# Re-split of the expert runs, deeper load and store rings, zero fills moved to the sync queue in pieces, and SBUF reclaimed by aliasing

A Trainium2 kernel in raw Bass, reviewed for correctness before it was run.

## The reference

~~~python
import numpy as np
import jax
import jax.numpy as jnp
def _softmax(x, axis=-1):
    return jax.nn.softmax(x, axis=axis)
def _gelu(x):
    return jax.nn.gelu(x, approximate=True)
def _silu(x):
    return jax.nn.silu(x)
def _sigmoid(x):
    return jax.nn.sigmoid(x)
def _layernorm(x, axis=-1, eps=1e-05):
    m = jnp.mean(x, axis=axis, keepdims=True)
    v = jnp.var(x, axis=axis, keepdims=True)
    return (x - m) / jnp.sqrt(v + eps)
def _scatter_add(tgt, idx, src, axis=0):
    return tgt.at[idx].add(src)
def _segment_sum(src, seg, n):
    return jax.ops.segment_sum(src, seg, n)
kernel_name = 'mk_macaron_d1_jaxref_r8_cd50b3'
def setup_inputs(seed: int=0):
    np.random.seed(seed)
    _w = jnp.asarray
    def _L0_attn_setup():
        import jax, jax.numpy as jnp
        import numpy as np
        B, S, D = (4, 256, 128)
        def _wkv(k, v, time_decay, u):
            w = -jnp.exp(time_decay)
            b, s, d = k.shape
            aa = jnp.zeros((b, d), k.dtype)
            bb = jnp.zeros((b, d), k.dtype)
            pp = jnp.full((b, d), -1e+30, k.dtype)
            def step(carry, kv):
                aa, bb, pp = carry
                kk, vv = kv
                ww = u + kk
                p = jnp.maximum(pp, ww)
                e1 = jnp.exp(pp - p)
                e2 = jnp.exp(ww - p)
                out = (e1 * aa + e2 * vv) / (e1 * bb + e2)
                ww2 = w + pp
                p2 = jnp.maximum(ww2, kk)
                e1b = jnp.exp(ww2 - p2)
                e2b = jnp.exp(kk - p2)
                return ((e1b * aa + e2b * vv, e1b * bb + e2b, p2), out)
            _, outs = jax.lax.scan(step, (aa, bb, pp), (k.transpose(1, 0, 2), v.transpose(1, 0, 2)))
            return outs.transpose(1, 0, 2)
        key = jax.random.key(seed)
        ks = jax.random.split(key, 10)
        s = 0.02
        return {'x': jax.random.normal(ks[0], (B, S, D), jnp.float32), 'time_mix_k': jax.random.uniform(ks[1], (1, 1, D), jnp.float32), 'time_mix_v': jax.random.uniform(ks[2], (1, 1, D), jnp.float32), 'time_mix_r': jax.random.uniform(ks[3], (1, 1, D), jnp.float32), 'time_decay': jax.random.normal(ks[4], (D,), jnp.float32) * 0.1, 'time_first': jax.random.normal(ks[5], (D,), jnp.float32) * 0.1, 'Wk': jax.random.normal(ks[6], (D, D), jnp.float32) * s, 'Wv': jax.random.normal(ks[7], (D, D), jnp.float32) * s, 'Wr': jax.random.normal(ks[8], (D, D), jnp.float32) * s, 'Wo': jax.random.normal(ks[9], (D, D), jnp.float32) * s}
    _L0_attn_in = _L0_attn_setup()
    def _L0_ffn_setup():
        import jax, jax.numpy as jnp
        import numpy as np
        TOP_K = 2
        key = jax.random.key(seed)
        ks = jax.random.split(key, 5)
        B, T, D, F, E = (4, 256, 128, 512, 8)
        s = 0.02
        return {'x': jax.random.normal(ks[0], (B, T, D), jnp.float32), 'gate_w': jax.random.normal(ks[1], (D, E), jnp.float32) * s, 'w1': jax.random.normal(ks[2], (E, D, F), jnp.float32) * s, 'w3': jax.random.normal(ks[3], (E, D, F), jnp.float32) * s, 'w2': jax.random.normal(ks[4], (E, F, D), jnp.float32) * s}
    _L0_ffn_in = _L0_ffn_setup()
    _d = {'L0_attn_x': _L0_attn_in['x'], 'L0_attn_time_mix_k': _L0_attn_in['time_mix_k'], 'L0_attn_time_mix_v': _L0_attn_in['time_mix_v'], 'L0_attn_time_mix_r': _L0_attn_in['time_mix_r'], 'L0_attn_time_decay': _L0_attn_in['time_decay'], 'L0_attn_time_first': _L0_attn_in['time_first'], 'L0_attn_Wk': _L0_attn_in['Wk'], 'L0_attn_Wv': _L0_attn_in['Wv'], 'L0_attn_Wr': _L0_attn_in['Wr'], 'L0_attn_Wo': _L0_attn_in['Wo'], 'L0_ffn_gate_w': _L0_ffn_in['gate_w'], 'L0_ffn_w1': _L0_ffn_in['w1'], 'L0_ffn_w3': _L0_ffn_in['w3'], 'L0_ffn_w2': _L0_ffn_in['w2']}
    _x0 = _d['L0_attn_x']
    _d['L0_attn_x'] = jax.random.normal(jax.random.fold_in(jax.random.key(seed), 1), (8, 512, 128), dtype=_x0.dtype)
    del _x0
    return _d
def reference(L0_attn_x, L0_attn_time_mix_k, L0_attn_time_mix_v, L0_attn_time_mix_r, L0_attn_time_decay, L0_attn_time_first, L0_attn_Wk, L0_attn_Wv, L0_attn_Wr, L0_attn_Wo, L0_ffn_gate_w, L0_ffn_w1, L0_ffn_w3, L0_ffn_w2):
    def _L0_attn_ref(x, time_mix_k, time_mix_v, time_mix_r, time_decay, time_first, Wk, Wv, Wr, Wo):
        import jax, jax.numpy as jnp
        import numpy as np
        B, S, D = (4, 256, 128)
        def _wkv(k, v, time_decay, u):
            w = -jnp.exp(time_decay)
            b, s, d = k.shape
            aa = jnp.zeros((b, d), k.dtype)
            bb = jnp.zeros((b, d), k.dtype)
            pp = jnp.full((b, d), -1e+30, k.dtype)
            def step(carry, kv):
                aa, bb, pp = carry
                kk, vv = kv
                ww = u + kk
                p = jnp.maximum(pp, ww)
                e1 = jnp.exp(pp - p)
                e2 = jnp.exp(ww - p)
                out = (e1 * aa + e2 * vv) / (e1 * bb + e2)
                ww2 = w + pp
                p2 = jnp.maximum(ww2, kk)
                e1b = jnp.exp(ww2 - p2)
                e2b = jnp.exp(kk - p2)
                return ((e1b * aa + e2b * vv, e1b * bb + e2b, p2), out)
            _, outs = jax.lax.scan(step, (aa, bb, pp), (k.transpose(1, 0, 2), v.transpose(1, 0, 2)))
            return outs.transpose(1, 0, 2)
        shifted = jnp.concatenate([jnp.zeros_like(x[:, :1, :]), x[:, :-1, :]], axis=1)
        xk = x * time_mix_k + shifted * (1.0 - time_mix_k)
        xv = x * time_mix_v + shifted * (1.0 - time_mix_v)
        xr = x * time_mix_r + shifted * (1.0 - time_mix_r)
        k = jnp.einsum('bsd,ed->bse', xk, Wk)
        v = jnp.einsum('bsd,ed->bse', xv, Wv)
        r = jax.nn.sigmoid(jnp.einsum('bsd,ed->bse', xr, Wr))
        wkv = _wkv(k, v, time_decay, time_first)
        out = jnp.einsum('bsd,ed->bse', r * wkv, Wo)
        return out
    def _L0_ffn_ref(x, gate_w, w1, w3, w2):
        import jax, jax.numpy as jnp
        import numpy as np
        TOP_K = 2
        logits = jnp.einsum('btd,de->bte', x, gate_w)
        probs = jax.nn.softmax(logits, axis=-1)
        expert_weights, expert_indices = jax.lax.top_k(probs, TOP_K)
        expert_weights = expert_weights / expert_weights.sum(-1, keepdims=True)
        E = w1.shape[0]
        out = jnp.zeros_like(x)
        for i in range(E):
            wi = jnp.where(expert_indices == i, expert_weights, 0.0).sum(-1)
            h = jax.nn.silu(jnp.einsum('btd,df->btf', x, w1[i])) * jnp.einsum('btd,df->btf', x, w3[i])
            out = out + jnp.einsum('btf,fd->btd', h, w2[i]) * wi[..., None]
        return out
    x = L0_attn_x
    x = x + 0.5 * _L0_ffn_ref(_layernorm(x, axis=-1), L0_ffn_gate_w, L0_ffn_w1, L0_ffn_w3, L0_ffn_w2)
    x = x + _L0_attn_ref(_layernorm(x, axis=-1), L0_attn_time_mix_k, L0_attn_time_mix_v, L0_attn_time_mix_r, L0_attn_time_decay, L0_attn_time_first, L0_attn_Wk, L0_attn_Wv, L0_attn_Wr, L0_attn_Wo)
    x = x + 0.5 * _L0_ffn_ref(_layernorm(x, axis=-1), L0_ffn_gate_w, L0_ffn_w1, L0_ffn_w3, L0_ffn_w2)
    return x
_drawn_inputs = setup_inputs
def setup_inputs(seed=0):
    import zlib
    import numpy as np
    out = dict(_drawn_inputs(seed))
    spreads = {}
    factors = {'L0_attn_time_mix_k': 8.0,
     'L0_attn_time_mix_v': 8.0,
     'L0_attn_time_mix_r': 8.0,
     'L0_attn_time_decay': 8.0,
     'L0_attn_time_first': 8.0,
     'L0_attn_Wk': 8.0,
     'L0_attn_Wv': 4.048,
     'L0_attn_Wr': 8.0,
     'L0_attn_Wo': 4.162,
     'L0_ffn_gate_w': 7.76,
     'L0_ffn_w1': 6.832,
     'L0_ffn_w3': 6.801,
     'L0_ffn_w2': 6.792}
    for name, (base, spread) in spreads.items():
        noise = np.random.default_rng([zlib.crc32(name.encode()), seed]).standard_normal(out[name].shape)
        drawn = base * np.exp(spread * noise) if base else spread * noise
        out[name] = jnp.asarray(drawn.astype(out[name].dtype))
    for name, factor in factors.items():
        out[name] = (out[name] * factor).astype(out[name].dtype)
    return out
~~~

## The kernel before

This version passed the check below.

Parts that the change does not touch are left out, as marked.

~~~python
from collections import Counter, namedtuple
from contextlib import ExitStack
import concourse.bass as bass
from concourse import mybir
ALU = mybir.AluOpType
ACT = mybir.ActivationFunctionType
AX = mybir.AxisListType
F32 = mybir.dt.float32
F16 = mybir.dt.float16
BF16 = mybir.dt.bfloat16
I32 = mybir.dt.int32
U8 = mybir.dt.uint8
P = 128
B, S, D = 8, 512, 128
E, F, TOPK = 8, 512, 2
FC = F // P
JU = S // P
FIRST = (2, 2, 2, 2)
SECOND = (3, 3, 2)
UNITS = FIRST + SECOND
R1 = len(FIRST)
RUNS = len(UNITS)
SET = tuple(r % R1 for r in range(RUNS))
SETS = max(SET) + 1
U0 = tuple(sum(UNITS[r // R1 * R1:r]) for r in range(RUNS))
UG = max(UNITS)
JG = UG * JU
T = 128
STEPS = tuple((u * S * TOPK + E * (T - 1)) // T for u in UNITS)
SINGLES = E + 1
PAIRS = tuple((n - SINGLES) // 2 for n in STEPS)
NQ = tuple(n + SINGLES for n in PAIRS)
ROWS = tuple(max(STEPS[g::R1]) * T for g in range(SETS))
START = tuple(sum(STEPS[:r]) for r in range(RUNS + 1))
QSTART = tuple(sum(NQ[:r]) for r in range(RUNS + 1))
TILES = START[RUNS]
assert all(n == 2 * p + SINGLES for n, p in zip(STEPS, PAIRS)) and len(SECOND) <= R1
UPW, DNW = 4 * F // 2, FC * D
WORDS = UPW + DNW
EPS = 1e-5
WS = 64.0
MAGIC = 0x5F3759DF
NEG = -1e30
BIG = 3e38
STEEP = 60.0
XSLOTS = 3
SLOTS = 3
YSLOTS = 4
RING = 6
SKEW = 3
NORM = ("stats", "rsqrt", "norm", "hi", "lo", "turn", "xnT", "logits", "keep")
MIX = ("combine", "mstats", "mrsqrt", "mnorm", "hi_m", "lo_m", "turn_m", "xT", "pk", "k", "pv", "v", "peak", "pr", "r",
       "gaps", "exps", "sum_a", "sum_b", "weigh", "divide", "divide2", "att", "out", "add")
CHOOSE = ("pick", "pick2", "count", "place", "place2", "scatter", "tiles", "weights")
FINISH = ("combine", "write")
MIX_DONE = MIX.index("att") + 1
NEEDS = {"turn": ("norm",), "pv": ("xT",), "pr": ("xT",), "peak": ("k",), "gaps": ("peak",), "sum_a": ("exps", "v"),
         "sum_b": ("exps",), "divide": ("weigh", "r"), "scatter": ("place2",), "tiles": ("place2",),
         "weights": ("pick2",)}
HOLDS = [("turn", "A", "xnT"), ("turn_m", "A", "xT"), ("pv", "A", "v"), ("out", "A", "add"), ("count", "A", "place2"),
         ("logits", "B", "keep"), ("pk", "B", "k"), ("pr", "B", "r"), ("count", "B", "place"),
         ("xnT", "xnT", "keep"), ("pick", "routing", "weights"), ("peak", "gaps", "exps"), ("exps", "exps", "weigh"),
         ("sum_a", "sums", "att")]
WORK = {"dve": {"combine": 2.6, "stats": 1.3, "mstats": 1.3, "rsqrt": 2.2, "mrsqrt": 2.2, "lo": 0.7, "lo_m": 0.7,
                "peak": 2.0, "gaps": 1.4, "sum_a": 1.9, "sum_b": 1.9, "weigh": 1.4, "divide": 1.6, "divide2": 1.8,
                "att": 1.6, "add": 0.7, "pick": 1.7, "pick2": 1.8, "place": 2.3, "place2": 2.0, "tiles": 0.9,
                "weights": 0.2},
        "act": {"norm": 1.7, "mnorm": 1.7, "hi": 0.6, "hi_m": 0.6, "xnT": 0.6, "keep": 0.2, "xT": 1.0, "k": 0.6,
                "v": 0.6, "r": 0.6, "exps": 4.3},
        "pe": {"turn": 0.45, "logits": 0.9, "turn_m": 0.85, "pk": 1.3, "pv": 1.3, "pr": 1.3, "count": 0.9, "out": 0.9},
        "sp": {"write": 0.0, "scatter": 0.0}}
ENGINE = {step: eng for eng in WORK for step in WORK[eng]}
UP, TURN, DOWN, COPY_T, COPY_Y, SILU, H = 0.67, 0.055, 0.92, 0.3, 0.28, 0.6, 0.69
HOP, LAND, SEND, LOAD = 0.1, 2.6, 1.1, 2.3
SLIP = {"dve": 6.5, "act": 2.6, "pe": 2.0}
SPACE = 1.5
EARLY = -1
LEAD = 2
def tile_of(t):
    run = max(r for r in range(RUNS) if START[r] <= t)
    i = t - START[run]
    if i < 2 * PAIRS[run]:
        return QSTART[run] + i // 2, i % 2, 2
    return QSTART[run] + i - PAIRS[run], 0, 1
TILE_OF = [tile_of(t) for t in range(TILES)]
FIRST_STEP = [next(t for t in range(TILES) if TILE_OF[t][0] == q) for q in range(QSTART[RUNS])]
def last_step(q):
    return FIRST_STEP[q] + TILE_OF[FIRST_STEP[q]][2] - 1
class Chain:
    def __init__(self, steps, run, unit, due, start, follows=()):
        self.steps, self.run, self.unit, self.due, self.start = steps, run, unit, due, start
        self.follows, self.ends = list(follows), {}
    def next(self):
        return self.steps[len(self.ends)] if len(self.ends) < len(self.steps) else None
    def end(self):
        return self.ends.get(self.steps[-1])
class Clock:
    def __init__(self):
# ... lines 99 to 101 left out
        self.turn(0, 0.0)
    def turn(self, q, at):
        run, n = max(r for r in range(RUNS) if QSTART[r] <= q), TILE_OF[FIRST_STEP[q]][2]
        at = max(at, self.rows[run], self.rT.get(q - 1, 0.0))
# ... lines 106 to 120 left out
def make_plan():
# ... lines 122 to 131 left out
    for g in range(R1):
        for b in range(UNITS[g]):
            u = U0[g] + b
            need = next(r for r in range(R1, RUNS) if U0[r] <= u < U0[r] + UNITS[r])
            mixed[u] = gathered[g, b] = chain(MIX, g, b, (START[need], 2 + u), never)
        for run in range(R1, RUNS):
            if U0[run] + UNITS[run] in range(U0[g] + 1, U0[g] + UNITS[g] + 1):
                route(run, [chain(NORM, run, b, (START[run], 1), 0.0, [mixed[U0[run] + b]])
                            for b in range(UNITS[run])])
    for run in range(R1, RUNS - 1):
        for b in range(UNITS[run]):
            gathered[run, b] = chain(FINISH, run, b, (START[min(run + 2, RUNS - 1)], 3), never)
    plan, first, one = [], range(UNITS[0]), range(UNITS[1])
    def soon(run, *steps):
        plan.extend((EARLY, step, run, b) for step, b in steps)
    soon(0, *(("stats", b) for b in first), ("rsqrt", 0), ("split", 0))
    soon(0, *((step, b) for b in first for step in ("norm", "turn")[:2 - min(b, 1)]))
    soon(0, ("xnT", 0), ("hi", 0), ("lo", 0), ("split", 1))
    for b in first:
        soon(0, *((step, b + 1) for step in ("turn", "hi", "lo") if b + 1 in first), ("logits", b), ("keep", b))
        soon(0, *((step, b + 1) for step in ("xnT",) if b + 1 in first))
    soon(0, ("split", 2), *((step, 0) for step in CHOOSE))
    soon(1, *(("stats", b) for b in one), ("rsqrt", 0))
    soon(0, ("split", 3), ("split", 4))
    soon(1, *((step, b) for b in one for step in ("norm", "turn", "xnT", "hi", "lo", "logits", "keep")))
    soon(0, *(("split", e) for e in range(5, E)))
    clock, transfers, waiting = Clock(), [], []
    free, held, freed = clock.free, {}, {}
    normed = []
    left = {run: UNITS[run] * JU * TOPK for run in range(1, RUNS)}
    def ready(c):
        step, ends = c.next(), c.ends
        lane = [other for other in chains[:chains.index(c)] if other.steps is c.steps]
        if step is None or c.start == never or any(len(other.ends) <= len(ends) for other in lane):
            return None
        times = [c.start] + [ends[need] for need in NEEDS.get(step, c.steps[max(len(ends) - 1, 0):len(ends)])
                             if need in ends]
        if not ends:
            times += [other.end() for other in c.follows]
        if step == "xT":
            times += [other.ends.get("att") for other in lane[:-1]]
# ... lines 173 to 200 left out
    def send(tile, until):
        while True:
            now = [w for w in waiting if w[1] <= until and not (w[2] == "gather" and any(
                c.next() == "combine" for c in chains if c.unit == w[4][0][0] and gathered.get((c.run, c.unit)) is c
                and c.run < w[3]))]
# ... lines 206 to 215 left out
            if not many:
                waiting.remove(first)
                if name == "gather":
                    gathered[run, transfers[-1][3]].start = free["pool"] + LAND
# ... lines 220 to 236 left out
    for tile in range(TILES):
        clock.tile(tile)
# ... lines 239 to 259 left out
PLAN, TRANSFERS, _ = make_plan()
# ... lines 261 to 265 left out
def wait(eng, sem, value):
    if not isinstance(value, int) or value > 0:
        eng.wait_ge(sem, value)
def in_order(tile, step, before_tiles=None):
    for _, name, run, b in (p for p in PLAN if p[0] == EARLY):
        step(name, run, b)
# ... lines 272 to 280 left out
def macaron_kernel(nc, x, channel_vecs, att_w, gate, w1, w3, w2, out):
    with ExitStack() as ctx:
        def sb(name, shape, dt=F32):
            return ctx.enter_context(nc.sbuf_tensor(name, shape, dt))
        def ps(name, shape, dt=F32):
            return ctx.enter_context(nc.psum_tensor(name, shape, dt))
        def sem(name):
            return ctx.enter_context(nc.semaphore(name))
        rows_in = [nc.dram_tensor(f"rows_in{g}", (ROWS[g], 2 * D), F16, kind="Internal").ap() for g in range(SETS)]
        rows_out = [nc.dram_tensor(f"rows_out{g}", (ROWS[g], D), F32, kind="Internal").ap() for g in range(SETS)]
        xres = sb("xres", [P, B * JU, D])
        ffn_w = sb("ffn_w", [P, E, WORDS])
        shared = sb("shared", [P, 2 * E * F])
        gate_w = sb("gate_w", [P, E])
        att_raw = sb("att_raw", [P, 4, D])
        qkv_f = sb("qkv_f", [P, 6, D])
        qkv_w = sb("qkv_w", [P, 6, 2, D], F16)
        vecs = sb("vecs", [P, 5])
        omix = sb("omix", [P, 3])
        wdec = sb("wdec", [P, 2])
        wfull = sb("wfull", [P, S])
        ident = sb("ident", [P, P])
        ident16 = sb("ident16", [P, P], F16)
        upper = sb("upper", [P, P], BF16)
        ones16 = sb("ones16", [P, P], BF16)
        zrow = sb("zrow", [P, 2 * D], F16)
        e_desc = sb("e_desc", [P, JG, E])
        t_iota = sb("t_iota", [P, max(PAIRS + (SINGLES,)), E])
        stats = sb("stats", [P, JU, 6])
        mv = sb("mv", [P, B, JU, 2])
# ... lines 311 to 330 left out
        ne = sb("ne", [P, 5, E])
        tcmp = sb("tcmp", [P, max(NQ), E])
        teid = sb("teid", [P, max(NQ)])
        slotf = sb("slotf", [P, TOPK, JG])
        slot = sb("slot", [P, 2, B * JU], I32)
        wts = sb("wts", [P, 2, B * JU])
        ed = sb("ed", [P, 2, JG])
        eid = sb("eid", [P, QSTART[RUNS]], I32)
        rin = sb("rin", [P, SLOTS, 2, 2 * D], F16)
        rT = sb("rT", [P, 2, 2, 2 * T], F16)
        sil = sb("sil", [P, 2, FC * T])
        h = sb("h", [P, RING, FC * T])
        yrow = sb("yrow", [P, YSLOTS, D])
        yg = sb("yg", [P, UG, TOPK, JU, D])
        xT = sb("xT", [P, 2, 2, S + 2], F16)
        kk = sb("kk", [P, 2, S])
        vv = sb("vv", [P, 2, S])
        tr = sb("tr", [P, 2, S])
        stage_w = shared[:].rearrange("p (a k f) -> p a k f", a=2, k=E)
        used = [0]
        def part(cols):
            used[0] += cols
            return shared[:, used[0] - cols:used[0]]
        pp, aa, bb = (part(S + 1) for _ in range(3))
        dd, mn, e1, kv, num, den, tm, att = (part(S) for _ in range(8))
        mxx, e2 = (part(2 * S).rearrange("p (a s) -> p a s", a=2) for _ in range(2))
# ... lines 357 to 411 left out
        A_STEPS = ("turn", "turn_m", "pv", "out", "count")
        B_STEPS = ("logits", "pk", "pr", "count")
        NORMS = ("norm", "mnorm")
        RSQRTS = ("rsqrt", "mrsqrt")
        SPLITS = {"norm": "hi", "mnorm": "hi_m"}
        def units(run, b):
            u = U0[run] + b
            return u, slice(u * JU, (u + 1) * JU)
        def xn_slot(name, run, b):
            return (count(NORMS, (name, run, b)) - 1) % XSLOTS
        xv = x.rearrange("b (j p) d -> p (b j) d", p=P)
        def load_x(queue, g):
            js = slice(U0[g] * JU, (U0[g] + UNITS[g]) * JU)
            queue.dma_start(xres[:, js, :], xv[:, js, :]).then_inc(s_x[g], 16)
        def fill(queue, g, start, end, filled):
            rows = rows_in[g][start:end, :].rearrange("(r p) c -> p r c", p=P)
            queue.dma_start(rows, zrow[:, None, :].to_broadcast([P, (end - start) // P, 2 * D])).then_inc(filled[g], 16)
        @block.sync
        def _(sp):
            ov = out.rearrange("b (j p) d -> p (b j) d", p=P)
            def stage(e):
                for n, a in enumerate((w1, w3)):
                    sp.dma_start(stage_w[:, n, e, :], a[e, :, :]).then_inc(s_stage[e], 16)
            load_x(sp, 0)
            sp.dma_start(gate_w[:], gate).then_inc(s_gate, 16)
            sp.dma_start(vecs[:], channel_vecs).then_inc(s_vecs, 16)
            stage(0)
            stage(1)
            load_x(sp, 1)
            for e in range(2, E):
                stage(e)
            sp.wait_ge(s_zrow, 1)
            fill(sp, 0, 0, STEPS[0] * T, s_fill)
            sp.dma_start(att_raw[:], att_w).then_inc(s_attw, 16)
            for e in range(E):
                sp.dma_start(ffn_w[:, e, UPW:WORDS].rearrange("p (c d) -> p c d", d=D),
                             w2[e, :, :].rearrange("(c p) d -> p c d", p=P)).then_inc(s_w2, 16)
            def load(q):
                t = FIRST_STEP[q]
                run, n = run_of(t), TILE_OF[t][2]
                if t == START[run]:
                    sp.wait_ge(s_scat[SET[run]], 16 * TOPK * JU * sum(UNITS[SET[run]:run + 1:R1]))
                wait(sp, s_turn, q - SLOTS + 1)
                at = (t - START[run]) * T
                sp.dma_start(rin[:, q % SLOTS, 0:n, :],
                             rows_in[SET[run]][at:at + n * T, :].rearrange("(n p) c -> p n c", p=P)
                             ).then_inc(s_rin[q % SLOTS], 16)
            def store(t):
                run = run_of(t)
                at = (t - START[run]) * T
                sp.wait_ge(s_yrow, t + 1)
                sp.dma_start(rows_out[SET[run]][at:at + T, :], yrow[:, t % YSLOTS, :]
                             ).then_inc(s_yst[t % YSLOTS], 16)
            def step(name, run, b):
                if name == "write":
                    u, js = units(run, b)
                    sp.wait_ge(s_comb, count(("combine",), ("combine", run, b)))
                    sp.dma_start(ov[:, js, :], xres[:, js, :]).then_inc(s_out, 16)
            for q in range(SLOTS):
                load(q)
            for t in range(TILES + SKEW + 1):
                if t < TILES and TILE_OF[t][1] == 0 and TILE_OF[t][0] + SLOTS < QSTART[RUNS]:
                    load(TILE_OF[t][0] + SLOTS)
                if t > SKEW:
                    store(t - SKEW - 1)
                for _, name, run, b in (p for p in PLAN if p[0] == t < TILES):
                    step(name, run, b)
            last_steps(step)
            sp.wait_ge(s_out, 16 * B)
        @block.gpsimd
        def _(pool):
            pool.memset(ident[:], 0.0).then_inc(s_const, 1)
            pool.memset(upper[:], 0.0).then_inc(s_const, 1)
            pool.wait_ge(s_const, 2)
            pool.affine_select(out=ident[:], in_=ident[:], compare_op=ALU.not_equal, fill=1.0, base=0,
                               pattern=[[-1, P]], channel_multiplier=1).then_inc(s_const, 1)
            pool.affine_select(out=upper[:], in_=upper[:], compare_op=ALU.is_ge, fill=1.0, base=0,
                               pattern=[[-1, P]], channel_multiplier=1).then_inc(s_const, 1)
            pool.wait_ge(s_const, 4)
            pool.tensor_copy(ident16[:], ident[:]).then_inc(s_const, 1)
            pool.iota(e_desc[:], [[0, JG], [-1, E]], E, 0, allow_small_or_imprecise_dtypes=True).then_inc(s_const, 1)
            pool.iota(t_iota[:], [[1, max(PAIRS + (SINGLES,))], [0, E]], 0, 0, allow_small_or_imprecise_dtypes=True).then_inc(s_const, 1)
            def scatter(run, b, j, c):
                g = SET[run]
                at = (U0[run] + b) * JU + j
                if (b, j, c) == (0, 0, 0):
                    pool.wait_ge(s_slots, run + 1)
                    pool.wait_ge(s_lo, max(count(("lo", "lo_m"), ("lo", run, i)) for i in range(UNITS[run])))
                    pool.wait_ge(s_fill[g], 16)
                    if run >= R1 and ROWS[g] > STEPS[g] * T:
                        pool.wait_ge(s_rest[g], 16)
                pool.indirect_dma_start(
                    rows_in[g][:], bass.IndirectOffsetOnAxis(ap=slot[:, c, at:at + 1], axis=0),
                    parts[:, at, :], None).then_inc(s_scat[g], 16)
            def gather(run, b, j, c):
                at = (U0[run] + b) * JU + j
                if (b, j, c) == (0, 0, 0):
                    for k in range(YSLOTS):
                        pool.wait_ge(s_yst[k], 16 * len(range(k, START[run + 1], YSLOTS)))
                if (j, c) == (0, 0):
                    before = [p[1:] for p in PLAN if p[1] == "gather" and p[3] == b]
                    at_b = before.index(("gather", run, b))
                    if at_b:
                        pool.wait_ge(s_comb, count(("combine",), ("combine", before[at_b - 1][1], b)))
                pool.indirect_dma_start(
                    yg[:, b, c, j, :], None, rows_out[SET[run]][0:STEPS[run] * T, :],
                    bass.IndirectOffsetOnAxis(ap=slot[:, c, at:at + 1], axis=0)).then_inc(s_gat[b], 16)
            def every(run, units):
# ... lines 520 to 522 left out
            for gate, name, *one in TRANSFERS:
                wait(pool, s_h, gate)
                if name == "scatter":
                    scatter(*one)
                else:
                    gather(*one)
            for one in every(RUNS - 1, range(UNITS[-1])):
                gather(*one)
        @block.scalar
        def _(act):
            act.wait_ge(s_vecs, 16)
            act.activation(wdec[:, 0:1], vecs[:, 3:4], ACT.Exp).then_inc(s_wexp, 1)
            def split(e):
                act.wait_ge(s_stage[e], 32)
                act.activation(up_w[:, e, 0::2, :], stage_w[:, :, e, :], ACT.Copy, scale=WS).then_inc(s_uphi, 1)
            def split_mix():
                act.wait_ge(s_qf, 1)
                act.activation(qkv_w[:, :, 0, :], qkv_f[:], ACT.Copy, scale=WS).then_inc(s_qhi, 1)
            def copy_T(q):
                n = TILE_OF[FIRST_STEP[q]][2] * T
                act.wait_ge(s_turn, q + 1)
                if q >= 2:
                    act.wait_ge(s_up3, last_step(q - 2) + 1)
                act.activation(rT[:, q % 2, :, 0:n], pT[:, :, 0:n], ACT.Copy).then_inc(s_rT, 1)
            def copy_y(t):
                act.wait_ge(s_y, t + 1)
                wait(act, s_yst[t % YSLOTS], 16 * (t // YSLOTS))
                act.activation(yrow[:, t % YSLOTS, :], py[:], ACT.Copy).then_inc(s_yrow, 1)
            def tile(t):
                if t > SKEW:
                    copy_y(t - SKEW - 1)
                if t + 1 < TILES and TILE_OF[t + 1][1] == 0:
                    copy_T(TILE_OF[t + 1][0])
                act.wait_ge(s_up1, t + 1)
                act.activation(sil[:, t % 2, :], pa[t % 2][:], ACT.Silu, scale=1.0 / WS).then_inc(s_sil, 1)
            def normalise(name, run, b):
                u, js = units(run, b)
                i, at = count(NORMS, (name, run, b)), xn_slot(name, run, b)
                scale = "mrsqrt" if name == "mnorm" else "rsqrt"
                act.wait_ge(s_rstd, count(RSQRTS, (scale, run, 0 if (scale, run < 2) == ("rsqrt", True) else b)))
                if i > XSLOTS:
                    order = [p[1:] for p in PLAN if p[1] in NORMS]
                    old, orun, ob = order[i - XSLOTS - 1]
                    act.wait_ge(s_lo, count(("lo", "lo_m"), ("lo" if old == "norm" else "lo_m", orun, ob)))
                    if old == "norm":
                        act.wait_ge(s_afull, count(A_STEPS, ("turn", orun, ob)))
                for j in range(JU):
                    ins = act.activation(xn[:, at, j, :], xres[:, js, :][:, j, :], ACT.Identity,
                                         bias=shift[:, u, j:j + 1], scale=rstd[:, u, j:j + 1])
                ins.then_inc(s_xn, 1)
            def step(name, run, b):
# ... lines 574 to 579 left out
                if name in ("hi", "hi_m"):
                    src = ("norm" if name == "hi" else "mnorm", run, b)
                    act.wait_ge(s_xn, count(NORMS, src))
                    act.activation(parts[:, js, 0:D], xn[:, xn_slot(*src), :, :], ACT.Copy).then_inc(s_hi, 1)
                if name == "xnT":
                    act.wait_ge(s_afull, count(A_STEPS, ("turn", run, b)))
                    wait(act, s_bfull, count(("xnT",), me) and last_logits(run, b))
                    act.activation(xnT[:], bkA[:], ACT.Copy).then_inc(s_aread, 1)
                if name == "keep":
                    act.wait_ge(s_bfull, count(B_STEPS, ("logits", run, b)))
                    wait(act, s_chosen, run)
                    act.activation(logit[:, b * JU:(b + 1) * JU, :],
                                   bkB[:, 0:JU * E].rearrange("p (j e) -> p j e", e=E), ACT.Copy).then_inc(s_bread, 1)
                if name == "count":
                    act.wait_ge(s_chosen, run + 1)
                    jg = JU * UNITS[run]
                    act.activation(ed[:, 0, 0:jg], ed[:, 1, 0:jg], ACT.Tanh, scale=0.5).then_inc(s_ed, 1)
                if name == "xT":
                    act.wait_ge(s_afull, count(A_STEPS, ("turn_m", run, b)))
                    act.activation(xT[:, u % 2, :, 2:S + 2], bkA[:].bitcast(F16).rearrange("p (h s) -> p h s", h=2),
                                   ACT.Copy).then_inc(s_aread, 1)
                if name == "k":
                    act.wait_ge(s_bfull, count(B_STEPS, ("pk", run, b)))
                    wait(act, s_att, count(("att",), ("att", run, b)) - 2)
                    act.activation(kk[:, u % 2, :], bkB[:], ACT.Copy, scale=1.0 / WS).then_inc(s_bread, 1)
                if name == "v":
                    act.wait_ge(s_afull, count(A_STEPS, ("pv", run, b)))
                    act.activation(vv[:, u % 2, :], bkA[:], ACT.Copy, scale=0.5 / WS).then_inc(s_aread, 1)
                if name == "r":
                    act.wait_ge(s_bfull, count(B_STEPS, ("pr", run, b)))
                    act.activation(tr[:, u % 2, :], bkB[:], ACT.Tanh, scale=0.5 / WS).then_inc(s_bread, 1)
                if name == "exps":
                    act.wait_ge(s_min, count(("gaps",), ("gaps", run, b)))
                    wait(act, s_sums, count(("weigh",), ("weigh", run, b)) - 1)
                    act.activation(e1, mn, ACT.Exp)
                    act.activation(e2[:], mxx[:], ACT.Exp, scale=-1.0).then_inc(s_exp, 1)
            def last_logits(run, b):
                i = count(("logits",), ("logits", run, b))
                order = [p[1:] for p in PLAN if p[1] == "logits"]
                return count(B_STEPS, order[i - 2]) if i >= 2 else 0
            def before_tiles():
                act.wait_ge(s_zrow, 1)
                for g in range(2, R1):
                    load_x(act, g)
                for g in range(1, R1):
                    fill(act, g, 0, STEPS[g] * T, s_fill)
                for g in range(SETS):
                    if ROWS[g] > STEPS[g] * T:
                        fill(act, g, STEPS[g] * T, ROWS[g], s_rest)
                copy_T(0)
                split_mix()
            in_order(tile, step, before_tiles=before_tiles)
            for t in range(TILES - SKEW - 1, TILES):
                copy_y(t)
        @block.vector
        def _(dve):
            chained = [0]
            def link(ins):
                chained[0] += 1
                ins.then_inc(s_chain, 1)
                dve.wait_ge(s_chain, chained[0])
            dve.memset(zrow[:], 0.0).then_inc(s_zrow, 1)
            dve.memset(ones16[:], 1.0)
            dve.memset(one_s[:], 1.0)
            dve.memset(pc[:, 0:1], 0.0)
            dve.memset(sc[:, 0:1], 0.0)
            dve.memset(wfull[:], 0.0)
            dve.memset(eid[:], 0)
            link(dve.memset(xT[:, :, :, 0:2], 0.0))
            def statistics(run, b):
                u, js = units(run, b)
                for j in range(JU):
                    ins = dve.bn_stats(stats[:, j, :], xres[:, js, :][:, j, :])
                link(ins)
                for j in range(JU):
                    ins = dve.bn_aggr(mv[:, u, j, :], stats[:, j, :])
                link(ins)
            def rsqrt(bs):
                v, r, w = var[:, bs, :], rstd[:, bs, :], nwt[:, bs, :]
                third = 8.0 / 3.0
                link(dve.tensor_scalar(v, mv[:, bs, :, 1], EPS, third * third, ALU.add, ALU.mult))
                link(dve.tensor_scalar(bits[:, bs, :], v.bitcast(I32), 1, None, ALU.logical_shift_right))
                link(dve.tensor_scalar(r.bitcast(I32), bits[:, bs, :], -1.0, float(MAGIC), ALU.mult, ALU.add))
                link(dve.tensor_tensor(w, r, r, ALU.mult))
# ... lines 664 to 671 left out
            def parts_lo(name, run, b):
                u, js = units(run, b)
                src = ("norm" if name == "lo" else "mnorm", run, b)
                dve.wait_ge(s_xn, count(NORMS, src))
                dve.wait_ge(s_hi, count(("hi", "hi_m"), (SPLITS[src[0]], run, b)))
                dve.tensor_tensor(parts[:, js, D:2 * D], xn[:, xn_slot(*src), :, :], parts[:, js, 0:D],
                                  ALU.subtract).then_inc(s_lo, 1)
            def pick_expert(run, c):
# ... lines 680 to 683 left out
                if c == 0:
                    dve.wait_ge(s_const, 7)
                    dve.wait_ge(s_bread, max(count(B_STEPS, ("logits", run, b)) for b in range(UNITS[run])))
                src = masked if c else lg
                link(dve.tensor_reduce(mx[c][:, 0:jg], src, AX.X, ALU.max))
# ... lines 689 to 699 left out
            def place(run):
                pairs, singles, low, base, more = (ne[:, i, :] for i in range(5))
                dve.wait_ge(s_bfull, count(B_STEPS, ("count", run, 0)))
                dve.tensor_scalar(nei[:, 0, :], bkB[:, 0:E], float(T - 1), None, ALU.add).then_inc(s_bread, 1)
                dve.wait_ge(s_bread, count(B_STEPS, ("count", run, 0)))
                dve.tensor_scalar(nei[:, 1, :], nei[:, 0, :], T.bit_length() - 1, None, ALU.logical_shift_right)
# ... lines 706 to 715 left out
            def place2(run):
# ... lines 717 to 730 left out
                link(dve.tensor_reduce(slotf[:, :, 0:jg], both, AX.X, ALU.add))
                dve.tensor_copy(slot[:, :, js], slotf[:, :, 0:jg]).then_inc(s_slots, 1)
            def tiles(run):
                np, nq = PAIRS[run], NQ[run]
# ... lines 735 to 742 left out
            def expert_weights(run):
# ... lines 744 to 746 left out
                half = 0.25 / WS
                dve.tensor_scalar(wts[:, 0, js], ed[:, 0, 0:jg], -half, half, ALU.mult, ALU.add)
                dve.tensor_scalar(wts[:, 1, js], ed[:, 0, 0:jg], half, half, ALU.mult, ALU.add)
            def split(e):
                dve.wait_ge(s_uphi, e + 1)
                dve.scalar_tensor_tensor(up_w[:, e, 1::2, :], stage_w[:, :, e, :], WS, up_w[:, e, 0::2, :],
                                         ALU.mult, ALU.subtract).then_inc(s_uplo, 1)
            def weights():
                dve.wait_ge(s_attw, 16)
                dve.wait_ge(s_vecs, 16)
                dve.wait_ge(s_wexp, 1)
                dve.wait_ge(s_uplo, E)
                dve.tensor_scalar(omix[:], vecs[:, 0:3], -1.0, 1.0, ALU.mult, ALU.add)
                link(dve.tensor_scalar(wdec[:, 0:1], wdec[:, 0:1], -1.0, None, ALU.mult))
                dve.tensor_tensor(wdec[:, 1:2], wdec[:, 0:1], vecs[:, 4:5], ALU.add)
                dve.tensor_scalar(wfull[:], wfull[:], wdec[:, 0:1], None, ALU.add)
                for i in range(3):
                    dve.tensor_scalar(qkv_f[:, i, :], att_raw[:, i, :], vecs[:, i:i + 1], None, ALU.mult)
                    ins = dve.tensor_scalar(qkv_f[:, 3 + i, :], att_raw[:, i, :], omix[:, i:i + 1], None, ALU.mult)
                ins.then_inc(s_qf, 1)
                dve.memset(pp[:, 0:1], NEG)
                dve.memset(aa[:, 0:1], 0.0)
                link(dve.memset(bb[:, 0:1], 0.0))
            def split_mix():
                dve.wait_ge(s_qf, 1)
                dve.wait_ge(s_qhi, 1)
                dve.scalar_tensor_tensor(qkv_w[:, :, 1, :], qkv_f[:], WS, qkv_w[:, :, 0, :],
                                         ALU.mult, ALU.subtract).then_inc(s_qlo, 1)
            def tile(t):
                dve.wait_ge(s_sil, t + 1)
                dve.wait_ge(s_up3, t + 1)
                if t >= RING:
                    dve.wait_ge(s_y, last_step(TILE_OF[t - RING][0]) + 1)
                dve.tensor_tensor(h[:, t % RING, :], sil[:, t % 2, :], pb[t % 2][:], ALU.mult).then_inc(s_h, 1)
            def combine(run, b):
                u, js = units(run, b)
                runs = [p[2] for p in PLAN if p[1] == "gather" and p[3] == b]
                dve.wait_ge(s_gat[b], 16 * TOPK * JU * (runs.index(run) + 1))
                for c in range(TOPK):
                    for j in range(JU):
                        xj = xres[:, js, :][:, j, :]
                        ins = dve.scalar_tensor_tensor(xj, yg[:, b, c, j, :], wts[:, c, u * JU + j:u * JU + j + 1],
                                                       xj, ALU.mult, ALU.add)
# ... lines 790 to 793 left out
            def step(name, run, b):
# ... lines 795 to 800 left out
                if name in ("stats", "mstats"):
                    if name == "stats" and run < R1:
                        dve.wait_ge(s_x[run], 16)
                    statistics(run, b)
                if name in ("rsqrt", "mrsqrt"):
# ... lines 806 to 813 left out
                    place(run)
                if name == "place2":
                    place2(run)
                if name == "tiles":
                    tiles(run)
                if name == "weights":
                    expert_weights(run)
                if name == "peak":
                    dve.wait_ge(s_bread, count(B_STEPS, ("pk", run, b)))
                    link(dve.tensor_tensor_scan(pp[:, 1:], wfull[:], k, NEG, ALU.add, ALU.max))
                    link(dve.scalar_tensor_tensor(dd, pp[:, 0:S], vecs[:, 4:5], k, ALU.subtract, ALU.subtract))
                if name == "gaps":
                    wait(dve, s_exp, count(("exps",), ("exps", run, b)) - 1)
                    dve.tensor_scalar(mn, dd, wdec[:, 1:2], 0.0, ALU.add, ALU.min)
                    dve.tensor_scalar(mxx[:, 0, :], dd, -STEEP, None, ALU.max)
                    dve.tensor_scalar(mxx[:, 1, :], dd, wdec[:, 1:2], 0.0, ALU.add, ALU.max).then_inc(s_min, 1)
                if name == "sum_a":
                    dve.wait_ge(s_exp, count(("exps",), ("exps", run, b)))
                    dve.wait_ge(s_aread, count(A_STEPS, ("pv", run, b)))
# ... lines 833 to 864 left out
        def _(pe):
            pe.wait_ge(s_const, 7)
            weight_bytes = ffn_w[:].rearrange("p e w -> p (e w)").bitcast(U8)
            def turn_tile(q):
                pe.wait_ge(s_rin[q % SLOTS], 16 * (q // SLOTS + 1))
                wait(pe, s_rT, q)
                for n in range(TILE_OF[FIRST_STEP[q]][2]):
# ... lines 872 to 928 left out
            def step(name, run, b):
# ... lines 930 to 940 left out
                if name == "logits":
                    pe.wait_ge(s_gate, 16)
                    pe.wait_ge(s_aread, count(A_STEPS, ("turn", run, b)))
                    for j in range(JU):
                        mm = pe.matmul(bkB[:, j * E:(j + 1) * E], xnT[:, j * P:(j + 1) * P], gate_w[:],
# ... lines 946 to 960 left out
                if name == "turn_m":
                    pe.wait_ge(s_lo, count(("lo", "lo_m"), ("lo_m", run, b)))
                    a16 = bkA[:].bitcast(F16)
                    for part in range(2):
# ... lines 965 to 990 left out
def kernel(L0_attn_x, L0_attn_time_mix_k, L0_attn_time_mix_v, L0_attn_time_mix_r, L0_attn_time_decay,
# ... lines 992 to 1008 left out
    args = [nc.dram_tensor(f"in_{n}", a.shape, mybir.dt.from_np(a.dtype), kind="ExternalInput").ap()
            for n, a in arrays.items()]
    out = nc.dram_tensor("out_0", (B, S, D), F32, kind="ExternalOutput").ap()
# ... lines 1012 to 1015 left out
~~~

## The change

The eight batch units are regrouped into runs of (2, 3, 1, 2) for the first feed-forward pass and (2, 2, 2, 2) for the second, so that the mixing work spreads more evenly under the expert tiles. The input ring grows to six slots and the output ring to ten, which hides more DMA latency. Zero fills and the late x loads leave the scalar queue: the sync queue issues the urgent ones up front and the rest as 256-row pieces, one per tile. Space is recovered by placing `qkv_f` inside `yg` and by replacing `wfull` with a broadcast of `wdec`.

~~~diff
--- before.py
+++ after.py
@@ -14,10 +14,10 @@
 B, S, D = 8, 512, 128
 E, F, TOPK = 8, 512, 2
 FC = F // P
 JU = S // P
-FIRST = (2, 2, 2, 2)
-SECOND = (3, 3, 2)
+FIRST = (2, 3, 1, 2)
+SECOND = (2, 2, 2, 2)
 UNITS = FIRST + SECOND
 R1 = len(FIRST)
 RUNS = len(UNITS)
 SET = tuple(r % R1 for r in range(RUNS))
@@ -43,12 +43,14 @@
 NEG = -1e30
 BIG = 3e38
 STEEP = 60.0
 XSLOTS = 3
-SLOTS = 3
-YSLOTS = 4
+SLOTS = 6
+YSLOTS = 10
 RING = 6
 SKEW = 3
+FILLED_FIRST = 2
+FILL = 256
 NORM = ("stats", "rsqrt", "norm", "hi", "lo", "turn", "xnT", "logits", "keep")
 MIX = ("combine", "mstats", "mrsqrt", "mnorm", "hi_m", "lo_m", "turn_m", "xT", "pk", "k", "pv", "v", "peak", "pr", "r",
        "gaps", "exps", "sum_a", "sum_b", "weigh", "divide", "divide2", "att", "out", "add")
 CHOOSE = ("pick", "pick2", "count", "place", "place2", "scatter", "tiles", "weights")
@@ -70,10 +72,10 @@
         "pe": {"turn": 0.45, "logits": 0.9, "turn_m": 0.85, "pk": 1.3, "pv": 1.3, "pr": 1.3, "count": 0.9, "out": 0.9},
         "sp": {"write": 0.0, "scatter": 0.0}}
 ENGINE = {step: eng for eng in WORK for step in WORK[eng]}
 UP, TURN, DOWN, COPY_T, COPY_Y, SILU, H = 0.67, 0.055, 0.92, 0.3, 0.28, 0.6, 0.69
-HOP, LAND, SEND, LOAD = 0.1, 2.6, 1.1, 2.3
-SLIP = {"dve": 6.5, "act": 2.6, "pe": 2.0}
+HOP, LAND, SEND, LOAD = 0.1, 4.0, 1.1, 3.0
+SLIP = {"dve": 5.0, "act": 2.2, "pe": 2.0}
 SPACE = 1.5
 EARLY = -1
 LEAD = 2
 def tile_of(t):
@@ -147,15 +149,15 @@
     soon(0, *(("stats", b) for b in first), ("rsqrt", 0), ("split", 0))
     soon(0, *((step, b) for b in first for step in ("norm", "turn")[:2 - min(b, 1)]))
     soon(0, ("xnT", 0), ("hi", 0), ("lo", 0), ("split", 1))
     for b in first:
-        soon(0, *((step, b + 1) for step in ("turn", "hi", "lo") if b + 1 in first), ("logits", b), ("keep", b))
+        soon(0, *((step, b + 1) for step in ("turn", "hi", "lo") if b + 1 in first), ("logits", b))
+        soon(0, *[("split", 2)][:b + 1 not in first], ("keep", b))
         soon(0, *((step, b + 1) for step in ("xnT",) if b + 1 in first))
-    soon(0, ("split", 2), *((step, 0) for step in CHOOSE))
+    soon(0, *((step, 0) for step in CHOOSE))
     soon(1, *(("stats", b) for b in one), ("rsqrt", 0))
-    soon(0, ("split", 3), ("split", 4))
+    soon(0, *(("split", e) for e in range(3, E)))
     soon(1, *((step, b) for b in one for step in ("norm", "turn", "xnT", "hi", "lo", "logits", "keep")))
-    soon(0, *(("split", e) for e in range(5, E)))
     clock, transfers, waiting = Clock(), [], []
     free, held, freed = clock.free, {}, {}
     normed = []
     left = {run: UNITS[run] * JU * TOPK for run in range(1, RUNS)}
@@ -292,14 +294,12 @@
         ffn_w = sb("ffn_w", [P, E, WORDS])
         shared = sb("shared", [P, 2 * E * F])
         gate_w = sb("gate_w", [P, E])
         att_raw = sb("att_raw", [P, 4, D])
-        qkv_f = sb("qkv_f", [P, 6, D])
         qkv_w = sb("qkv_w", [P, 6, 2, D], F16)
         vecs = sb("vecs", [P, 5])
         omix = sb("omix", [P, 3])
         wdec = sb("wdec", [P, 2])
-        wfull = sb("wfull", [P, S])
         ident = sb("ident", [P, P])
         ident16 = sb("ident16", [P, P], F16)
         upper = sb("upper", [P, P], BF16)
         ones16 = sb("ones16", [P, P], BF16)
@@ -341,8 +341,9 @@
         sil = sb("sil", [P, 2, FC * T])
         h = sb("h", [P, RING, FC * T])
         yrow = sb("yrow", [P, YSLOTS, D])
         yg = sb("yg", [P, UG, TOPK, JU, D])
+        qkv_f = yg[:].rearrange("p b c j d -> p (b c j) d")[:, 0:6, :]
         xT = sb("xT", [P, 2, 2, S + 2], F16)
         kk = sb("kk", [P, 2, S])
         vv = sb("vv", [P, 2, S])
         tr = sb("tr", [P, 2, S])
@@ -418,35 +419,47 @@
             u = U0[run] + b
             return u, slice(u * JU, (u + 1) * JU)
         def xn_slot(name, run, b):
             return (count(NORMS, (name, run, b)) - 1) % XSLOTS
-        xv = x.rearrange("b (j p) d -> p (b j) d", p=P)
-        def load_x(queue, g):
-            js = slice(U0[g] * JU, (U0[g] + UNITS[g]) * JU)
-            queue.dma_start(xres[:, js, :], xv[:, js, :]).then_inc(s_x[g], 16)
-        def fill(queue, g, start, end, filled):
-            rows = rows_in[g][start:end, :].rearrange("(r p) c -> p r c", p=P)
-            queue.dma_start(rows, zrow[:, None, :].to_broadcast([P, (end - start) // P, 2 * D])).then_inc(filled[g], 16)
+        def pieces(g, start, end, size):
+            return [(g, at, min(at + size, end)) for at in range(start, end, size)]
+        fills = [pieces(g, 0, STEPS[g] * T, ROWS[g] if g < FILLED_FIRST else FILL) for g in range(SETS)]
+        rests = [pieces(g, STEPS[g] * T, ROWS[g], FILL) for g in range(SETS)]
         @block.sync
         def _(sp):
+            xv = x.rearrange("b (j p) d -> p (b j) d", p=P)
             ov = out.rearrange("b (j p) d -> p (b j) d", p=P)
+            def load_x(g):
+                js = slice(U0[g] * JU, (U0[g] + UNITS[g]) * JU)
+                sp.dma_start(xres[:, js, :], xv[:, js, :]).then_inc(s_x[g], 16)
+            def fill(piece, filled):
+                g, start, end = piece
+                rows = rows_in[g][start:end, :].rearrange("(r p) c -> p r c", p=P)
+                sp.dma_start(rows, zrow[:, None, :].to_broadcast([P, (end - start) // P, 2 * D])).then_inc(filled[g], 16)
             def stage(e):
                 for n, a in enumerate((w1, w3)):
                     sp.dma_start(stage_w[:, n, e, :], a[e, :, :]).then_inc(s_stage[e], 16)
-            load_x(sp, 0)
+            load_x(0)
             sp.dma_start(gate_w[:], gate).then_inc(s_gate, 16)
             sp.dma_start(vecs[:], channel_vecs).then_inc(s_vecs, 16)
             stage(0)
             stage(1)
-            load_x(sp, 1)
+            load_x(1)
             for e in range(2, E):
                 stage(e)
             sp.wait_ge(s_zrow, 1)
-            fill(sp, 0, 0, STEPS[0] * T, s_fill)
+            for piece in fills[0]:
+                fill(piece, s_fill)
             sp.dma_start(att_raw[:], att_w).then_inc(s_attw, 16)
             for e in range(E):
                 sp.dma_start(ffn_w[:, e, UPW:WORDS].rearrange("p (c d) -> p c d", d=D),
                              w2[e, :, :].rearrange("(c p) d -> p c d", p=P)).then_inc(s_w2, 16)
+            for g in range(2, R1):
+                load_x(g)
+            for piece in fills[1]:
+                fill(piece, s_fill)
+            later = [(piece, s_fill) for g in range(2, SETS) for piece in fills[g]]
+            later += [(piece, s_rest) for g in range(SETS) for piece in rests[g]]
             def load(q):
                 t = FIRST_STEP[q]
                 run, n = run_of(t), TILE_OF[t][2]
                 if t == START[run]:
@@ -473,8 +486,10 @@
                 if t < TILES and TILE_OF[t][1] == 0 and TILE_OF[t][0] + SLOTS < QSTART[RUNS]:
                     load(TILE_OF[t][0] + SLOTS)
                 if t > SKEW:
                     store(t - SKEW - 1)
+                if t < len(later):
+                    fill(*later[t])
                 for _, name, run, b in (p for p in PLAN if p[0] == t < TILES):
                     step(name, run, b)
             last_steps(step)
             sp.wait_ge(s_out, 16 * B)
@@ -496,11 +511,11 @@
                 at = (U0[run] + b) * JU + j
                 if (b, j, c) == (0, 0, 0):
                     pool.wait_ge(s_slots, run + 1)
                     pool.wait_ge(s_lo, max(count(("lo", "lo_m"), ("lo", run, i)) for i in range(UNITS[run])))
-                    pool.wait_ge(s_fill[g], 16)
-                    if run >= R1 and ROWS[g] > STEPS[g] * T:
-                        pool.wait_ge(s_rest[g], 16)
+                    pool.wait_ge(s_fill[g], 16 * len(fills[g]))
+                    if run >= R1 and rests[g]:
+                        pool.wait_ge(s_rest[g], 16 * len(rests[g]))
                 pool.indirect_dma_start(
                     rows_in[g][:], bass.IndirectOffsetOnAxis(ap=slot[:, c, at:at + 1], axis=0),
                     parts[:, at, :], None).then_inc(s_scat[g], 16)
             def gather(run, b, j, c):
@@ -536,9 +551,9 @@
                 act.wait_ge(s_stage[e], 32)
                 act.activation(up_w[:, e, 0::2, :], stage_w[:, :, e, :], ACT.Copy, scale=WS).then_inc(s_uphi, 1)
             def split_mix():
                 act.wait_ge(s_qf, 1)
-                act.activation(qkv_w[:, :, 0, :], qkv_f[:], ACT.Copy, scale=WS).then_inc(s_qhi, 1)
+                act.activation(qkv_w[:, :, 0, :], qkv_f, ACT.Copy, scale=WS).then_inc(s_qhi, 1)
             def copy_T(q):
                 n = TILE_OF[FIRST_STEP[q]][2] * T
                 act.wait_ge(s_turn, q + 1)
                 if q >= 2:
@@ -617,16 +632,8 @@
                 i = count(("logits",), ("logits", run, b))
                 order = [p[1:] for p in PLAN if p[1] == "logits"]
                 return count(B_STEPS, order[i - 2]) if i >= 2 else 0
             def before_tiles():
-                act.wait_ge(s_zrow, 1)
-                for g in range(2, R1):
-                    load_x(act, g)
-                for g in range(1, R1):
-                    fill(act, g, 0, STEPS[g] * T, s_fill)
-                for g in range(SETS):
-                    if ROWS[g] > STEPS[g] * T:
-                        fill(act, g, STEPS[g] * T, ROWS[g], s_rest)
                 copy_T(0)
                 split_mix()
             in_order(tile, step, before_tiles=before_tiles)
             for t in range(TILES - SKEW - 1, TILES):
@@ -642,9 +649,8 @@
             dve.memset(ones16[:], 1.0)
             dve.memset(one_s[:], 1.0)
             dve.memset(pc[:, 0:1], 0.0)
             dve.memset(sc[:, 0:1], 0.0)
-            dve.memset(wfull[:], 0.0)
             dve.memset(eid[:], 0)
             link(dve.memset(xT[:, :, :, 0:2], 0.0))
             def statistics(run, b):
                 u, js = units(run, b)
@@ -758,9 +764,8 @@
                 dve.wait_ge(s_uplo, E)
                 dve.tensor_scalar(omix[:], vecs[:, 0:3], -1.0, 1.0, ALU.mult, ALU.add)
                 link(dve.tensor_scalar(wdec[:, 0:1], wdec[:, 0:1], -1.0, None, ALU.mult))
                 dve.tensor_tensor(wdec[:, 1:2], wdec[:, 0:1], vecs[:, 4:5], ALU.add)
-                dve.tensor_scalar(wfull[:], wfull[:], wdec[:, 0:1], None, ALU.add)
                 for i in range(3):
                     dve.tensor_scalar(qkv_f[:, i, :], att_raw[:, i, :], vecs[:, i:i + 1], None, ALU.mult)
                     ins = dve.tensor_scalar(qkv_f[:, 3 + i, :], att_raw[:, i, :], omix[:, i:i + 1], None, ALU.mult)
                 ins.then_inc(s_qf, 1)
@@ -769,9 +774,9 @@
                 link(dve.memset(bb[:, 0:1], 0.0))
             def split_mix():
                 dve.wait_ge(s_qf, 1)
                 dve.wait_ge(s_qhi, 1)
-                dve.scalar_tensor_tensor(qkv_w[:, :, 1, :], qkv_f[:], WS, qkv_w[:, :, 0, :],
+                dve.scalar_tensor_tensor(qkv_w[:, :, 1, :], qkv_f, WS, qkv_w[:, :, 0, :],
                                          ALU.mult, ALU.subtract).then_inc(s_qlo, 1)
             def tile(t):
                 dve.wait_ge(s_sil, t + 1)
                 dve.wait_ge(s_up3, t + 1)
@@ -819,9 +824,9 @@
                 if name == "weights":
                     expert_weights(run)
                 if name == "peak":
                     dve.wait_ge(s_bread, count(B_STEPS, ("pk", run, b)))
-                    link(dve.tensor_tensor_scan(pp[:, 1:], wfull[:], k, NEG, ALU.add, ALU.max))
+                    link(dve.tensor_tensor_scan(pp[:, 1:], wdec[:, 0:1].to_broadcast([P, S]), k, NEG, ALU.add, ALU.max))
                     link(dve.scalar_tensor_tensor(dd, pp[:, 0:S], vecs[:, 4:5], k, ALU.subtract, ALU.subtract))
                 if name == "gaps":
                     wait(dve, s_exp, count(("exps",), ("exps", run, b)) - 1)
                     dve.tensor_scalar(mn, dd, wdec[:, 1:2], 0.0, ALU.add, ALU.min)
~~~

## The check

The check is the build for the chip, then a run in the instruction-level simulator with its race detector on. The run must end, and the outputs must be finite and agree with the reference within bounds. The ways it can end:

A. it passes
B. a data race: two accesses to the same memory (SBUF, PSUM or DRAM) that nothing orders, a PSUM bank conflict among them
C. a semaphore race: a wait that different increments can meet, or an increment or clear that is not ordered with a wait and can change what the wait sees
D. deadlock or hang: instructions wait on each other for ever, whether the build finds the cycle, the simulator stops, or the run times out
E. NaN or inf turns up in an output or on the way
F. wrong values: finite, but they differ from the reference by more than the check allows
G. a read of memory that was never written or still holds another tile's data, or an access out of bounds
H. the build refuses the kernel: no space, an operand or instruction that the hardware rules do not allow, or a check of the builder such as low-precision accumulation
I. the chip stops the program with an error

## The review, before the run

**Derived numbers.** `U0` = (0,2,5,6,0,2,4,6) and `STEPS` = (23,31,15,23,23,23,23,23). `START` = 0,23,54,69,92,115,138,161,184. `PAIRS` is 7, 11 or 3, so the `2 * p + SINGLES` assert holds. For the one-unit run, at most 15 tiles fit 3 pairs plus 9 singles.

**Fills.** `ROWS` = (23,31,23,23)·128.
- `fills` has 1, 1, 8 and 12 pieces. Only set 2 has a rest, rows 1920–2944 in 4 pieces.
- `later` holds 24 pieces, and the loop runs 188 trips.
- The pool waits `16 * len(fills[g])` and `16 * len(rests[g])`, which are the full totals. No partial count of DMAs in flight can satisfy them.
- Run 2 writes only rows below 1920, so the unwaited rest does not overlap it.
- Run 5 reuses set 1 with fewer rows, and the leftovers there are finite.

**Sync queue progress.** Run 0's fill is issued before `load(0)` can block. Run 1's first load comes at t=17, and its fill was issued before the loop. Scatter 2 needs t=7 and scatter 3 needs t=19. Neither stands before scatter 1 unless the hidden transfer sort reorders runs.

With six slots, sync blocks six tiles before a run starts, so stores from START−10 onward are held. `copy_y` with ten slots needs only the store ten tiles back, so scalar still reaches the boundary. A gather of the run just ending is ready only after the next scatter.

**Rings.** Loads wait `q - SLOTS + 1` on `s_turn`. `copy_y` waits `16 * (t // YSLOTS)`, so one transfer is in flight per semaphore. The gather's `len(range(k, START[run + 1], YSLOTS))` counts correctly for ten slots.

**`qkv_f` in `yg`.** Vector writes it, and both `split_mix` routines read it. The first gather into `yg[:, 0]` waits for all 23 stores of run 0. Those follow scalar's `before_tiles` and, through `s_h`, vector's program. Vector's call site is not shown, but the gather is far later.

**`wdec` broadcast.** It has the same values as `wfull` and the same start partition. The `wdec[:, 0:1]` write is linked, so the scan reads settled data.

**Early order.** `[("split", 2)][:b + 1 not in first]` yields the split only at b=1. Splits stay in ascending order, as `s_uphi, e + 1` needs. Three run-1 units fit the 12-row `logit` buffer.

**SBUF.** `rin` gains 3072 bytes and `yrow` 3072. `qkv_f` gives back 3072 and `wfull` 2048. `eid` adds 32, for a net of 1056 bytes per partition. The visible tiles plus an estimate for the hidden ones come to about 197 KB. The Trainium skill's SBUF page gives about 208 KiB usable on trn2. The reclaiming suggests little slack, but the total likely fits.

**Row reuse across runs.** Scatter into `rows_in[g]` for run g+4 always follows a gather of run g, which waits for all that run's stores.

`rows_out[1]` is the new case. Run 5 holds units 2 and 3, while unit 4, the third of run 1, goes to run 6. Run 5's stores into `rows_out[1]` therefore no longer depend by construction on `gather(1, 2)`. The order can come from vector placing `combine(1, 2)` before the `h` of tiles 115–116. From there it passes through `s_y`, `s_yrow` and the store.

That gather can go out near tile 60, and `yg` slot 2 has no other user. Unit 4 must be mixed, normalised and routed by tile 138. About 60 µs of vector work for units 4 and 5 and run 6's routing must fit before then. Combine is unit 4's first step, so it should land well before 115. The order rests on the plan rather than on a wait.

**Least trust:** `rows_out[1]` between `gather(1, 2)` and run 5's stores, then SBUF space and the replanned step order.

Chances: A 0.79, B 0.06, C 0.01, D 0.05, E 0.01, F 0.02, G 0.01, H 0.05, I 0.00.

Forecast: A.

## The result

The version passed the check. It also gave the right result on a Trainium2 chip.

## Why

The run ended, the race detector reported nothing and the outputs matched, so each doubtful place below held for this plan. The slips named are not run.

**Fills on the sync queue.** `later` holds 8 pieces for set 2, 12 for set 3 and 4 rest pieces, issued at trips 0 to 23. Sync first blocks on run 1 at trip 17, where `load(16)` waits for scatter 1. Of the fills, scatter 1 needs only set 1's, issued before the loop. Set 2's last piece is at trip 7 and set 3's at trip 19.

Suppose `later` had carried sets 2 and 3 and then set 1. Set 1's piece would fall at trip 20, behind `load(16)` in code order. Sync would wait at trip 17 for a scatter that waits for that piece. Set 0's fill likewise has to precede `load(0)`.

**Fill counts.** Several pieces are in flight on one semaphore, so only the total is meaningful. `pool.wait_ge(s_fill[g], 16 * len(fills[g]))` asks for 128 on set 2. The old constant 16 could have been met with pieces outstanding, and a late zero fill could have overwritten scattered rows.

**Rings.** `wait(sp, s_turn, q - SLOTS + 1)` makes a load wait until the slot's entry six back was turned. `wait(act, s_yst[t % YSLOTS], 16 * (t // YSLOTS))` waits for the store ten tiles back. Each `s_rin` and `s_yst` therefore has one DMA in flight, and the multiples of 16 name one DMA each. The gather's `len(range(k, START[run + 1], YSLOTS))` follows the constant: for run 0 it gives three stores for k = 0 to 2 and two for the other seven, 23 in all.

**Blocked stores.** While sync waits at trip 17, stores through tile 12 are out. Scalar's trip 22 copies tile 18, which needs only store 8, so scalar reaches the boundary. Run 0's first gather, if put before scatter 1 on the pool queue, would deadlock. It needs store 22, which sync issues after `load(16)`. The planner orders these, and part of it is not visible.

**`qkv_f` inside `yg`.** Its six rows all lie in `yg[:, 0]`, since each unit has eight. The first gather there waits for every store of run 0. Those stores follow scalar's `split_mix` in `before_tiles`. Vector's call is in lines left out; the clean race detector shows it is ordered too.

**`wdec` broadcast.** `wfull` was zero plus `wdec[:, 0:1]`, so the scan reads the same values. The negation that produces them is passed to `link`.

**`rows_out[1]`.** Run 1 holds units 2, 3 and 4, but run 5 takes only 2 and 3. Before the change, every unit of run 1 was taken by run 5 or an earlier run, so its gather preceded run 5's stores by construction. Now unit 4 goes to run 6.

An order for `gather(1, 2)` can come from vector's program. `combine(1, 2)` waits on `s_gat[b]` and, if it precedes the `h` of tile 115 or its pair, leads through `s_h`, `s_y` and `s_yrow` to the store. A plan that put that combine later would lose this path.

**Space.** The visible changes add 1056 bytes per partition, and the build accepted the total.

The evidence does not show the planned step numbers, how early unit 4's combine falls, or how much SBUF remains.

## On a chip

A simulator pass leaves open how real DMA completions interleave; the Trainium skill's DMA page says an intermediate semaphore value does not tell which bytes have landed, and the fill code waits for the full totals. This version also gave the right result on a Trainium2 chip, which covers correctness for that run; nothing shown tells whether the longer rings made it faster.

## The review in hindsight

The forecast of A was right. The deciding step was setting the fill trips against the first blocking load: "Run 1's first load comes at t=17, and its fill was issued before the loop." Together with the full-total waits, that closed the fills' deadlock and semaphore suspicions with numbers, apart from the hidden order of the transfers.

Naming `rows_out[1]` as least trusted was also sound. The change really does replace an order by construction with an order that rests on the plan.

"About 60 µs of vector work" agrees with the planner's `WORK` estimates: 21.1 for each unit's mixing, 4.2 for each unit's normalising and 8.9 for the routing, 59.5 in all. Two supports were thinner than they read. The total "about 197 KB" rests on an estimate for hidden tiles; only the net of 1056 bytes was itemised. Nine more ring semaphores, three from `SLOTS` and six from `YSLOTS`, were not set against the limit on semaphores. Neither turned out to matter.

## What to carry to other kernels

When fills or loads move onto a queue that also blocks, number the trip at which each is issued and the trip at which the queue first waits for something that needs it. When one DMA becomes several on the same semaphore, the wait has to become the full total. When work is regrouped between passes over shared DRAM buffers, check each unit whose next run now comes after the run that next writes the buffer, and find what orders that unit's read of the buffer before those writes. An order that comes only from a generated plan must be checked again for every new plan.
